# A change to a kernel

A Trainium2 kernel in Tile. Each change is traced through the code before it is run; then its result is given, and at the end why.

## The inputs

From the reference program:

~~~python
kernel_name = 'mk_sandwich_d2_jaxref_r8_1cc07a'
~~~

The reference program's inputs, by name, type and shape:

~~~text
L0_attn_hidden_states: float32 [4, 512, 512]
L0_attn_Wq: float32 [512, 512]
L0_attn_Wkv: float32 [512, 32]
L0_attn_Wo: float32 [512, 512]
L0_ffn_q_scales: float32 [512, 16]
L0_ffn_q_vals: int32 [512, 16, 32]
L0_ffn_bias: float32 [512]
L1_attn_Wq: float32 [4096, 512]
L1_attn_Wkr: float32 [512, 512]
L1_attn_Wdk: float32 [512, 512]
L1_attn_Wupk: float32 [512, 512]
L1_attn_Wupv: float32 [1024, 512]
L1_attn_Wo: float32 [512, 4096]
L1_ffn_w_gate: float32 [8, 170, 64]
L1_ffn_w_up: float32 [8, 170, 64]
L1_ffn_w_down: float32 [8, 64, 170]
~~~

## The kernel

This version passes the check below.

~~~python
from contextlib import ExitStack
import numpy as np
import concourse.bass as bass
import concourse.tile as tile
from concourse import mybir
from concourse.masks import make_identity
F32 = mybir.dt.float32
F32R = mybir.dt.float32r
F16 = mybir.dt.float16
BF = mybir.dt.bfloat16
I32 = mybir.dt.int32
AF = mybir.ActivationFunctionType
ALU = mybir.AluOpType
AX = mybir.AxisListType
PSUM = bass.MemoryType.PSUM
DRAM = bass.MemoryType.DRAM
B, S, D = 4, 512, 512
NT = B * S // 128
KC = D // 128
NEG = -1e30
def oct_signs():
    t = np.zeros((8, 8, 8), np.int64)
    t[0, 0, 0] = 1
    for i in range(1, 8):
        t[0, i, i] = t[i, 0, i] = 1
        t[i, i, 0] = -1
    for a, b, c in ((1, 2, 3), (1, 4, 5), (1, 7, 6), (2, 4, 6), (2, 5, 7), (3, 4, 7), (3, 6, 5)):
        for x, y, z in ((a, b, c), (b, c, a), (c, a, b)):
            t[x, y, z] = 1
            t[y, x, z] = -1
    return t
SIGN = oct_signs()
def f(ap):
    return ap.bitcast(F32)
class Ctx:
    pass
def make_consts(tc, nc, pool, aps):
    c = Ctx()
    c.ident = pool.tile([128, 128], F32, name="ident")
    make_identity(nc, c.ident)
    c.mask = pool.tile([128, 512], F32, name="mask")
    nc.sync.dma_start(c.mask, aps["c_mask"])
    c.ident_b = pool.tile([128, 128], BF, name="ident_b")
    nc.vector.tensor_copy(c.ident_b, c.ident)
    c.maskT_b = pool.tile([128, 4, 128], BF, name="maskT_b")
    c.aps = aps
    c.mhalf = pool.tile([128, 1], F32, name="mhalf")
    nc.vector.memset(c.mhalf, -0.5)
    return c
def load_split(nc, pool, raws, name, src, shape, eng):
    h = pool.tile(shape, F32R, name=name + "_h")
    l = pool.tile(shape, F32R, name=name + "_l")
    nc.gpsimd.dma_start(h, src)
    n = shape[1]
    for i in range(n):
        raw = raws.tile([128] + shape[2:], F32, name="raw", tag="raw")
        nc.sync.dma_start(raw, src[:, i])
        eng.tensor_tensor(l[:, i], raw, f(h[:, i]), ALU.subtract)
    return h, l
def ln_small(nc, c, pool, src):
    st = pool.tile([128, 6], F32, name="ln_st", tag="ln_st")
    nc.vector.bn_stats(st, src)
    mv = pool.tile([128, 2], F32, name="ln_mv", tag="ln_mv")
    nc.vector.bn_aggr(mv, st)
    ve = pool.tile([128, 1], F32, name="ln_ve", tag="ln_ve")
    nc.vector.tensor_scalar(ve, mv[:, 1:2], 1e-5, None, ALU.add)
    rs = pool.tile([128, 1], F32, name="ln_rs", tag="ln_rs")
    c.last_pow = nc.gpsimd.tensor_tensor(rs, ve, c.mhalf, ALU.pow)
    nm = pool.tile([128, 1], F32, name="ln_nm", tag="ln_nm")
    nc.vector.scalar_tensor_tensor(nm, mv[:, 0:1], -1.0, rs, ALU.mult, ALU.mult)
    return rs, nm
def ln_apply(nc, dst, src, rs, nm):
    nc.vector.tensor_scalar(dst, src, rs, nm, ALU.mult, ALU.add)
def transpose_split(nc, c, ps_pool, src, dst_h, dst_l):
    ps = ps_pool.tile([128, KC, 128], F32, name="mm", tag="mm")
    for k in range(KC):
        nc.tensor.transpose(ps[:, k, :], src[:, bass.ts(k, 128)], c.ident)
    nc.scalar.copy(dst_h, ps)
    nc.vector.tensor_tensor(dst_l, ps, f(dst_h), ALU.subtract)
def mm3(nc, ps, lh, ll, rh, rl, ks):
    n = len(ks)
    for j, k in enumerate(ks):
        nc.tensor.matmul(ps, lh(k), rh(k), start=(j == 0), stop=False)
        nc.tensor.matmul(ps, lh(k), rl(k), start=False, stop=False)
        nc.tensor.matmul(ps, ll(k), rh(k), start=False, stop=(j == n - 1))
def add_norm(nc, c, sm, pool, y, x, name, **kw):
    rs, nm = ln_small(nc, c, sm, y)
    o = pool.tile([128, D], F32, name=name, tag=name, **kw)
    nc.scalar.activation(o, y, AF.Identity, bias=nm, scale=rs)
    nc.gpsimd.tensor_tensor(o, o, x, ALU.add)
    return o
class Gens:
    def __init__(self):
        self.q = []
    def add(self, *gs):
        self.q += gs
    def step(self, n=1):
        for _ in range(n):
            if not self.q:
                return
            g = self.q.pop(0)
            try:
                next(g)
                self.q.append(g)
            except StopIteration:
                pass
    def drain(self):
        while self.q:
            self.step()
def r3(a):
    return a.rearrange("(k p) o -> p k o", p=128)
class A1:
    def __init__(self, tc, nc, c, aps, o_d, xtp, P):
        self.tc, self.nc, self.c, self.aps, self.o_d, self.xtp = tc, nc, c, aps, o_d, xtp
        self.wqp = P(name="a1wq", bufs=1)
        self.qp = P(name="a1q", bufs=2)
        self.wp = P(name="a1w", bufs=1)
        self.sm = P(name="a1sm", bufs=6)
        self.tmp = P(name="a1tmp", bufs=2)
        self.jp = P(name="a1j", bufs=2)
        self.pp = P(name="a1p", bufs=1)
        self.ox = P(name="a1ox", bufs=2)
        self.op = P(name="a1o", bufs=1)
        self.dp = P(name="a1d", bufs=4, space=DRAM)
        self.mmp = P(name="a1mm", bufs=2, space=PSUM)
        self.psS = P(name="a1psS", bufs=3, space=PSUM)
        self.psT = P(name="a1psT", bufs=2, space=PSUM)
        self.psO = P(name="a1psO", bufs=1, space=PSUM)
        self.vx, self.ot = {}, {}
    def load_x(self, b):
        self.x = []
        if b == 0:
            xs = self.op.tile([128, 4, D], F32, name="ot", tag="ot")
            for t in range(4):
                self.nc.sync.dma_start(xs[:, t], self.aps["x"][bass.ts(t, 128), :])
                self.x.append(xs[:, t])
            return
        for t in range(4):
            x = self.tmp.tile([128, D], F32, name="x", tag="x", bufs=2)
            self.nc.sync.dma_start(x, self.aps["x"][bass.ts(b * 4 + t, 128), :])
            self.x.append(x)
    def setup(self):
        nc, aps, wp = self.nc, self.aps, self.wp
        raw = self.pp.tile([128, KC, 128], F32, name="pe", tag="pe1")
        nc.scalar.dma_start(raw, r3(aps["a0_wk"]))
        self.wk_h = self.wqp.tile([128, KC, 128], F32R, name="wk_h")
        self.wk_l = self.wqp.tile([128, KC, 128], F32R, name="wk_l")
        raw2 = self.pp.tile([128, KC, 512], F32, name="pe", tag="pe0")
        nc.scalar.dma_start(raw2, r3(aps["a0_wq"]))
        nc.scalar.copy(self.wk_h, raw)
        nc.vector.tensor_tensor(self.wk_l, raw, f(self.wk_h), ALU.subtract)
        self.wq_h = self.wqp.tile([128, KC, 512], F32R, name="wq_h")
        self.wq_l = self.wqp.tile([128, KC, 512], F32R, name="wq_l")
        for k in range(KC):
            nc.scalar.copy(self.wq_h[:, k], raw2[:, k])
            nc.vector.tensor_tensor(self.wq_l[:, k], raw2[:, k], f(self.wq_h[:, k]), ALU.subtract)
    def setup_consts(self):
        nc, aps, wp = self.nc, self.aps, self.wp
        self.KS = []
        for i in range(2):
            pair = []
            for two in range(2):
                k = wp.tile([128, 512], F32R, name=f"KS{i}{two}")
                nc.gpsimd.memset(f(k), 0.0)
                nc.gpsimd.dma_start(k[48 + 64 * two:64 + 64 * two], aps["c_ks"])
                pair.append(k)
            self.KS.append(pair)
        nc.gpsimd.dma_start(self.c.maskT_b, aps["c_maskT"])
        self.zero = wp.tile([4, 512], F32, name="zero")
        nc.gpsimd.memset(self.zero, 0.0)
        self.QS = []
        for m in range(4):
            q = wp.tile([128, 4, 512], F32R, name=f"QS{m}")
            nc.gpsimd.dma_start(q[48:64], aps["c_qs"][0, m])
            nc.gpsimd.dma_start(q[112:128], aps["c_qs"][1, m])
            self.QS.append(q)
    def front(self, b):
        nc, c = self.nc, self.c
        xt_h = self.xtp.tile([128, KC, S], F32R, name="xt_h", tag="xt_h")
        xt_l = self.xtp.tile([128, KC, S], F32R, name="xt_l", tag="xt_l")
        self.xt = xt_h, xt_l
        xns = []
        for t in range(4):
            x = self.x[t]
            rs, nm = ln_small(nc, c, self.sm, x)
            xn = self.tmp.tile([128, D], F32, name="xn", tag="xn", bufs=3)
            ln_apply(nc, xn, x, rs, nm)
            xns.append(xn)
            if t >= 1:
                transpose_split(nc, c, self.mmp, xns[t - 1], xt_h[:, :, bass.ts(t - 1, 128)],
                                xt_l[:, :, bass.ts(t - 1, 128)])
                yield
        transpose_split(nc, c, self.mmp, xns[3], xt_h[:, :, bass.ts(3, 128)], xt_l[:, :, bass.ts(3, 128)])
        yield
        ps = self.mmp.tile([128, S], F32, name="mm", tag="mm")
        mm3(nc, ps, lambda k: self.wk_h[:, k], lambda k: self.wk_l[:, k],
            lambda k: xt_h[:, k], lambda k: xt_l[:, k], range(KC))
        for two in range(2):
            o = 64 * two
            ks = self.KS[b % 2][two]
            nc.scalar.activation(ks[o:o + 48], ps[o:o + 48], AF.Copy, scale=0.25)
            nc.vector.scalar_tensor_tensor(
                ks[o + 32:o + 48], ps[o + 32:o + 48], 0.25, f(ks[o + 32:o + 48]),
                ALU.mult, ALU.subtract)
        vt = self.qp.tile([32, S], F32, name="vt", tag="ql")
        nc.scalar.copy(vt, ps[32:64])
        yield
        psv = self.mmp.tile([128, 4, 32], F32, name="mmv", tag="mm")
        for t in range(4):
            nc.tensor.transpose(psv[:, t], vt[:, bass.ts(t, 128)], c.ident[:32, :32])
        vx = self.qp.tile([128, 4, 32], F32, name="vx", tag="vx")
        nc.gpsimd.memset(vx, 1.0)
        nc.vector.tensor_copy(vx[:, :, 0:16], psv[:, :, 16:32])
        self.vx[b] = vx
        yield
    def qproj(self, b, m):
        nc = self.nc
        xt_h, xt_l = self.xt
        ps = self.mmp.tile([128, S], F32, name="mm", tag="mm")
        mm3(nc, ps, lambda k: self.wq_h[:, k, bass.ts(m, 128)],
            lambda k: self.wq_l[:, k, bass.ts(m, 128)],
            lambda k: xt_h[:, k], lambda k: xt_l[:, k], range(KC))
        qh = self.qp.tile([128, S], F32R, name="qh", tag="qh")
        nc.scalar.copy(qh, ps)
        ql = self.qp.tile([128, S], F32R, name="ql", tag="ql")
        nc.vector.tensor_tensor(ql, ps, f(qh), ALU.subtract)
        dh = self.dp.tile([128, S], F32, name="qh_d", tag="qh_d")
        nc.sync.dma_start(dh, f(qh))
        dl = self.dp.tile([128, S], F32, name="ql_d", tag="ql_d")
        nc.sync.dma_start(dl, f(ql))
        vh = dh.rearrange("(pr two r) t -> two r pr t", two=2, r=16)
        vl = dl.rearrange("(pr two r) t -> two r pr t", two=2, r=16)
        for two in range(2):
            o = 64 * two
            nc.sync.dma_start(f(self.QS[m][o:o + 16]), vh[two])
            nc.sync.dma_start(f(self.QS[m][o + 16:o + 32]), vl[two])
            nc.sync.dma_start(f(self.QS[m][o + 32:o + 48]), vh[two])
            if b > 0:
                nc.sync.dma_start(f(self.QS[m][o + 58:o + 59]), self.zero)
    def max_head(self, b, m, j):
        nc = self.nc
        ks = self.KS[b % 2][j % 2]
        if j == 0:
            self.mn = self.sm.tile([128, 4, 8], F32, name="mn", tag="mn", bufs=2)
        mn = self.mn
        pr, two = j // 2, j % 2
        both = None
        for qb in range(4):
            nk = 128 * (qb + 1)
            nn = max(nk, 256)
            if qb == 1:
                ps = both[:, 256:]
            else:
                ps = self.psS.tile([128, 512], F32, name="ps", tag="ps")
                both = ps
            nc.tensor.matmul(ps[:, :nn], self.QS[m][:, pr, bass.ts(qb, 128)],
                             ks[:, :nn], start=True, stop=True)
            jk = self.jp.tile([128, 512], BF, name="jk", tag="jk")
            nc.vector.tensor_tensor_reduce(
                out=jk[:, :nk], in0=ps[:, :nk], in1=self.c.mask[:, 384 - 128 * qb:512],
                scale=-1.0, scalar=3e38, op0=ALU.add, op1=ALU.min,
                accum_out=mn[:, qb, two * 4 + pr:two * 4 + pr + 1])
    def max_end(self, m, mn):
        nc = self.nc
        pm = self.mmp.tile([8, 4, 128], F32, name="mm", tag="mm")
        for qb in range(4):
            nc.tensor.transpose(pm[:, qb], mn[:, qb], self.c.ident)
        mt = self.sm.tile([8, S], F32R, name="mt", tag="mt", bufs=2)
        nc.scalar.copy(mt, pm.rearrange("a b c -> a (b c)"))
        for two in range(2):
            r = 64 * two + 58
            nc.sync.dma_start(f(self.QS[m][r:r + 1]), f(mt[4 * two:4 * two + 4]))
    def exp_piece(self, b, m, j):
        nc, c = self.nc, self.c
        vx = self.vx[b]
        two, kb = j // 4, j % 4
        ks = self.KS[b % 2][two]
        if kb == 0:
            self.po = self.psO.tile([128, S], F32, name="po", tag="po")
        po = self.po
        pe = self.pp.tile([128, 4, 512 - 128 * kb], F32, name="pe", tag=f"pe{kb}")
        for qb in range(kb, 4):
            ps = self.psT.tile([128, 4, 128], F32, name="pt", tag="pt")
            nc.tensor.matmul(ps, ks[:, bass.ts(kb, 128)],
                             self.QS[m][:, :, bass.ts(qb, 128)],
                             start=True, stop=(qb != kb))
            if qb == kb:
                nc.tensor.matmul(ps, c.ident_b, c.maskT_b, start=False, stop=True)
            nc.scalar.activation(pe[:, :, bass.ts(qb - kb, 128)], ps, AF.Exp)
        return lambda: self.pv_piece(b, m, two, kb, pe, po, vx)
    def pv_piece(self, b, m, two, kb, pe, po, vx):
        nc = self.nc
        for hh in range(4):
            nc.tensor.matmul(po[32 * hh:32 * hh + 32, 128 * kb:512], vx[:, kb, :],
                             pe[:, hh], start=(kb == 0), stop=(kb == 3),
                             tile_position=(0, 32 * hh))
        if kb < 3:
            return None
        oxt = self.ox.tile([128, S], F32, name="oxt", tag="oxt")
        nc.scalar.copy(oxt, po)
        return lambda: self.o_piece(b, m, two, oxt)
    def o_piece(self, b, m, two, oxt):
        nc = self.nc
        if m == 0 and two == 0:
            self.ot[b] = self.op.tile([128, 4, D], F32, name="ot", tag="ot")
        ot = self.ot[b]
        ps = self.mmp.tile([128, 4, 4, 32], F32, name="mm", tag="mm")
        for t in range(4):
            nc.tensor.transpose(ps[:, t].rearrange("p a b -> p (a b)"), oxt[:, bass.ts(t, 128)], self.c.ident)
        ri = self.sm.tile([128, 4, 4, 1], F32, name="ri", tag="ri")
        nc.vector.reciprocal(ri, ps[:, :, :, 16:17])
        g = m * 2 + two
        nc.vector.tensor_tensor(
            ot[:, :, bass.ts(g, 64)].rearrange("p t (h d) -> p t h d", d=16),
            ps[:, :, :, 0:16], ri.to_broadcast([128, 4, 4, 16]), ALU.mult)
        if g == 7:
            nc.gpsimd.dma_start(self.o_d[b].rearrange("(t p) d -> p t d", p=128), ot)
        return None
    def begin(self):
        self.load_x(0)
        self.setup()
        fr = self.front(0)
        for _ in range(4):
            next(fr)
        with self.tc.issue_after(self.c.last_pow.ins):
            self.setup_consts()
        for _ in fr:
            pass
        self.load_x(1)
        for m in range(4):
            self.qproj(0, m)
    def run(self, extra):
        LAG = 11
        pend = []
        ends = None
        total = 32 * B
        for u in range(total + LAG + 4):
            i, j = u // 8, u % 8
            if j == 4:
                r, b = (i + 2) % 4, (i + 2) // 4
                if 1 <= b < B:
                    if r == 0:
                        for _ in self.front(b):
                            pass
                        if b + 1 < B:
                            self.load_x(b + 1)
                    self.qproj(b, r)
            if u < total:
                self.max_head(i // 4, i % 4, j)
            if ends is not None:
                self.max_end(*ends)
                ends = None
            if u < total and j == 7:
                ends = i % 4, self.mn
            todo, pend = pend, []
            v = u - LAG
            nxt = self.exp_piece(v // 32, (v // 8) % 4, v % 8) if 0 <= v < total else None
            extra(u)
            for fn in todo:
                r_ = fn()
                if r_ is not None:
                    pend.append(r_)
            if nxt is not None:
                pend.append(nxt)
class A2:
    def __init__(self, tc, nc, c, aps, o_d, x2_d, xt_d, k_d, v_d, xtp, P):
        self.tc, self.nc, self.c, self.aps, self.xtp = tc, nc, c, aps, xtp
        self.o_d, self.x2_d, self.xt_d, self.k_d, self.v_d = o_d, x2_d, xt_d, k_d, v_d
        self.wp = P(name="a2w", bufs=1, side="right")
        self.tmp = P(name="a2tmp", bufs=2, side="right")
        self.op = P(name="a2o", bufs=2, side="right")
        self.sm = P(name="a2sm", bufs=6, side="right")
        self.mmp = None
        self.xt = {}
    def setup1(self):
        nc, aps, wp = self.nc, self.aps, self.wp
        self.wo_h = wp.tile([128, KC, 512], F32R, name="wo_h")
        self.wo_l = wp.tile([128, KC, 512], F32R, name="wo_l")
        self.w0_h = wp.tile([128, KC, 512], F32R, name="w0_h")
        self.w0_l = wp.tile([128, KC, 512], F32R, name="w0_l")
        self.b0 = wp.tile([128, 512], F32, name="b0")
        nc.sync.dma_start(self.b0, aps["f0_b"])
        for k in range(KC):
            raw = self.tmp.tile([128, 512], F32, name="xn1", tag="xn", bufs=3)
            nc.sync.dma_start(raw, r3(aps["a0_wo"])[:, k])
            nc.scalar.copy(self.wo_h[:, k], raw)
            nc.gpsimd.tensor_tensor(self.wo_l[:, k], raw, f(self.wo_h[:, k]), ALU.subtract)
            yield
        for k in range(KC):
            qv = self.tmp.tile([128, 512], I32, name="x1", tag="x1", bufs=3)
            nc.sync.dma_start(qv, aps["f0_q"][bass.ts(k, 128), :])
            qs = self.tmp.tile([128, 512], F32, name="xn1", tag="xn", bufs=3)
            nc.sync.dma_start(qs, aps["f0_s"][bass.ts(k, 128), :])
            w = self.tmp.tile([128, 512], F32, name="x2", tag="x2", bufs=2)
            nc.vector.scalar_tensor_tensor(w, qv, -128.0, qs, ALU.add, ALU.mult)
            nc.scalar.copy(self.w0_h[:, k], w)
            nc.gpsimd.tensor_tensor(self.w0_l[:, k], w, f(self.w0_h[:, k]), ALU.subtract)
            yield
    def open2(self, P):
        self.wp2 = P(name="a2w2", bufs=1)
        self.xp = P(name="a2x", bufs=1)
        self.ev = P(name="a2e", bufs=3)
        self.tr = P(name="a2t", bufs=2)
    def setup2(self):
        nc, aps, wp = self.nc, self.aps, self.wp2
        self.W = {}
        n_ = 0
        for nm, n in (("wdk", 512), ("wkr", 512), ("wupk", 512), ("wupv", 1024)):
            h = wp.tile([128, KC, n], F32R, name=nm + "_h")
            l = wp.tile([128, KC, n], F32R, name=nm + "_l")
            src = r3(aps["a1_" + nm])
            for k in range(KC):
                for o in range(0, n, 512):
                    cs = bass.ds(o, 512)
                    raw = self.tr.tile([128, 512], F32, name="rp_a", tag="rp_a")
                    nc.sync.dma_start(raw, src[:, k, cs])
                    nc.scalar.copy(h[:, k, cs], raw)
                    eng = nc.gpsimd if k % 2 else nc.vector
                    eng.tensor_tensor(l[:, k, cs], raw, f(h[:, k, cs]), ALU.subtract)
            self.W[nm] = h, l
        self.cosk = wp.tile([128, S], F32, name="cosk")
        nc.sync.dma_start(self.cosk, aps["c_cosk"])
        self.sink = wp.tile([128, S], F32, name="sink")
        nc.sync.dma_start(self.sink, aps["c_sink"])
    def post(self, b, t):
        nc, c = self.nc, self.c
        T = b * 4 + t
        ot = self.tmp.tile([128, D], F32, name="po_ot", tag="po_ot", bufs=1)
        nc.gpsimd.dma_start(ot, self.o_d[b][bass.ts(t, 128), :])
        xr = self.tmp.tile([128, D], F32, name="xr", tag="xr", bufs=2)
        nc.gpsimd.dma_start(xr, self.aps["x"][bass.ts(T, 128), :])
        yield
        oth = self.op.tile([128, KC, 128], F32R, name="oth", tag="oth")
        otl = self.op.tile([128, KC, 128], F32R, name="otl", tag="otl")
        transpose_split(nc, c, self.mmp, ot, oth, otl)
        yield
        y = self.mmp.tile([128, D], F32, name="mm", tag="mm")
        mm3(nc, y, lambda k: oth[:, k], lambda k: otl[:, k],
            lambda k: self.wo_h[:, k], lambda k: self.wo_l[:, k], range(KC))
        x1 = add_norm(nc, c, self.sm, self.tmp, y, xr, "x1", bufs=3)
        rs, nm = ln_small(nc, c, self.sm, x1)
        xn = self.tmp.tile([128, D], F32, name="xn1", tag="xn", bufs=3)
        ln_apply(nc, xn, x1, rs, nm)
        yield
        yield
        yield
        yield
        x1h = self.op.tile([128, KC, 128], F32R, name="x1h", tag="oth")
        x1l = self.op.tile([128, KC, 128], F32R, name="x1l", tag="otl")
        transpose_split(nc, c, self.mmp, xn, x1h, x1l)
        yield
        y = self.mmp.tile([128, D], F32, name="mm", tag="mm")
        mm3(nc, y, lambda k: x1h[:, k], lambda k: x1l[:, k],
            lambda k: self.w0_h[:, k], lambda k: self.w0_l[:, k], range(KC))
        yb = self.tmp.tile([128, D], F32, name="yb", tag="yb", bufs=1)
        nc.vector.tensor_tensor(yb, y, self.b0, ALU.add)
        x2 = add_norm(nc, c, self.sm, self.tmp, yb, x1, "x2", bufs=2)
        nc.gpsimd.dma_start(self.x2_d[bass.ts(T, 128), :], x2)
        rs, nm = ln_small(nc, c, self.sm, x2)
        xn = self.tmp.tile([128, D], F32, name="xn2", tag="xn", bufs=3)
        ln_apply(nc, xn, x2, rs, nm)
        yield
        yield
        yield
        yield
        if t == 0:
            self.xt[b] = (self.xtp.tile([128, KC, S], F32R, name="xt_h", tag="xt_h"),
                          self.xtp.tile([128, KC, S], F32R, name="xt_l", tag="xt_l"))
        xt = self.xt[b]
        ts = bass.ts(t, 128)
        transpose_split(nc, c, self.mmp, xn, xt[0][:, :, ts], xt[1][:, :, ts])
        yield
        if t == 3:
            for i in range(2):
                nc.sync.dma_start(self.xt_d[i][b], f(xt[i]))
    def store_k(self, b, gp, off, h, l):
        for i, t in enumerate((h, l)):
            for hf in range(2):
                self.nc.sync.dma_start(
                    self.k_d[i][b][2 * gp:2 * gp + 2, 64 * hf + off:64 * hf + off + 32, :],
                    f(t[64 * hf:64 * hf + 64]))
    def proj(self, b):
        nc = self.nc
        xt_h, xt_l = self.xt[b]
        ct_h = self.xp.tile([128, KC, S], F32R, name="ct_h", tag="ct_h")
        ct_l = self.xp.tile([128, KC, S], F32R, name="ct_l", tag="ct_l")
        def dm(nm, m, xh, xl):
            wh, wl = self.W[nm]
            ps = self.mmp.tile([128, S], F32, name="mm", tag="mm")
            mm3(nc, ps, lambda k: wh[:, k, bass.ts(m, 128)], lambda k: wl[:, k, bass.ts(m, 128)],
                lambda k: xh[:, k], lambda k: xl[:, k], range(KC))
            return ps
        def hl():
            return (self.ev.tile([128, S], F32R, name="ev_h", tag="ev_h"),
                    self.ev.tile([128, S], F32R, name="ev_l", tag="ev_l"))
        for m in range(KC):
            ps = dm("wdk", m, xt_h, xt_l)
            nc.scalar.copy(ct_h[:, m], ps)
            nc.vector.tensor_tensor(ct_l[:, m], ps, f(ct_h[:, m]), ALU.subtract)
            yield
        for gp in range(4):
            ps = dm("wkr", gp, xt_h, xt_l)
            h, l = hl()
            rope(nc, self.tr, h, l, ps, self.cosk, self.sink)
            self.store_k(b, gp, 0, h, l)
            yield
        for gp in range(4):
            ps = dm("wupk", gp, ct_h, ct_l)
            h, l = hl()
            nc.scalar.copy(h, ps)
            nc.vector.tensor_tensor(l, ps, f(h), ALU.subtract)
            self.store_k(b, gp, 32, h, l)
            yield
        wuv_h, wuv_l = self.W["wupv"]
        for t in range(4):
            for hf in range(2):
                ps = self.mmp.tile([128, S], F32, name="mm", tag="mm")
                mm3(nc, ps, lambda k: ct_h[:, k, bass.ts(t, 128)], lambda k: ct_l[:, k, bass.ts(t, 128)],
                    lambda k: wuv_h[:, k, bass.ts(hf, 512)], lambda k: wuv_l[:, k, bass.ts(hf, 512)],
                    range(KC))
                h, l = hl()
                nc.scalar.copy(h, ps)
                nc.vector.tensor_tensor(l, ps, f(h), ALU.subtract)
                for i, e in enumerate((h, l)):
                    nc.sync.dma_start(
                        self.v_d[i][b][4 * hf:4 * hf + 4, :, t, :].rearrange("g p d -> p g d"),
                        f(e.rearrange("p (g d) -> p g d", g=4)))
                yield
    def run(self):
        live = []
        for b in range(B):
            for n, _ in enumerate(self.proj(b)):
                P = b * 20 + n + 4
                if P % 20 in (0, 3, 6, 9) and P // 20 + 1 < B:
                    live.append(self.post(P // 20 + 1, (P % 20) // 3))
                if P == 4:
                    live += [self.post(1, 0), self.post(1, 1)]
                for g in list(live):
                    try:
                        next(g)
                    except StopIteration:
                        live.remove(g)
def rope(nc, tmp, dst_h, dst_l, ps, cos, sin):
    a = tmp.tile([128, S], F32, name="rp_a", tag="rp_a")
    nc.vector.tensor_tensor(a, ps, cos, ALU.mult)
    r = tmp.tile([128, S], F32, name="rp_b", tag="rp_b")
    nc.vector.tensor_tensor(r[0:64], ps[64:128], sin[0:64], ALU.mult)
    nc.vector.tensor_tensor(r[64:128], ps[0:64], sin[64:128], ALU.mult)
    nc.gpsimd.tensor_tensor(a, a, r, ALU.add)
    nc.scalar.copy(dst_h, a)
    nc.gpsimd.tensor_tensor(dst_l, a, f(dst_h), ALU.subtract)
def phase_b(tc, nc, c, aps, xt_d, k_d, v_d, acc, P, expand):
    if True:
        cp = P(name="bc", bufs=1)
        wqp = P(name="bwq", bufs=4)
        wop = P(name="bwo", bufs=6)
        raws = P(name="braw", bufs=2)
        xp = P(name="bx", bufs=2)
        kvp = P(name="bkv", bufs=2)
        qp = P(name="bq", bufs=6)
        tmp = P(name="bt", bufs=1)
        sp = P(name="bs", bufs=8)
        pp = P(name="bp", bufs=3)
        op = P(name="bo", bufs=2)
        sm = P(name="bsm", bufs=8)
        mmp = P(name="bmm", bufs=2, space=PSUM)
        psS = P(name="bS", bufs=3, space=PSUM)
        psT = P(name="bT", bufs=2, space=PSUM)
        psO = P(name="bO", bufs=1, space=PSUM)
        cosq = cp.tile([128, S], F32, name="cosq")
        nc.sync.dma_start(cosq, aps["c_cosq"])
        sinq = cp.tile([128, S], F32, name="sinq")
        nc.sync.dma_start(sinq, aps["c_sinq"])
        W = {}
        X = {}
        KV = {}
        Q = {}
        def load_w(which, g, j):
            h = 4 * g + j
            pool = wqp if which == "q" else wop
            src = aps["a1_wq"][h] if which == "q" else aps["a1_wo"][h]
            wh = pool.tile([128, 512], F32R, name="w_h", tag="w_h")
            wl = pool.tile([128, 512], F32R, name="w_l", tag="w_l")
            nc.gpsimd.dma_start(wh, src)
            raw = raws.tile([128, 512], F32, name="raw", tag="raw")
            nc.sync.dma_start(raw, src)
            nc.gpsimd.tensor_tensor(wl, raw, f(wh), ALU.subtract)
            W[which, h] = wh, wl
        def load_x(u):
            b = u % 4
            xh = xp.tile([128, KC, S], F32R, name="xh", tag="xh")
            xl = xp.tile([128, KC, S], F32R, name="xl", tag="xl")
            nc.sync.dma_start(f(xh), xt_d[0][b])
            nc.sync.dma_start(f(xl), xt_d[1][b])
            X[u] = xh, xl
        def load_kv(u):
            g, b = u // 4, u % 4
            ts = []
            for i, nm in enumerate(("kh", "kl")):
                t = kvp.tile([128, S], F32R, name=nm, tag=nm)
                nc.sync.dma_start(f(t), k_d[i][b][g])
                ts.append(t)
            for i, nm in enumerate(("vh", "vl")):
                t = kvp.tile([128, 4, 128], F32R, name=nm, tag=nm)
                nc.sync.dma_start(f(t), v_d[i][b][g])
                ts.append(t)
            KV[u] = ts
        def qproj(u, j):
            h = 4 * (u // 4) + j
            wh, wl = W["q", h]
            xh, xl = X[u]
            ps = mmp.tile([128, S], F32, name="mm", tag="mm")
            mm3(nc, ps, lambda k: wh[:, bass.ts(k, 128)], lambda k: wl[:, bass.ts(k, 128)],
                lambda k: xh[:, k], lambda k: xl[:, k], range(KC))
            qh = qp.tile([128, S], F32R, name="qh", tag="qh")
            ql = qp.tile([128, S], F32R, name="ql", tag="ql")
            rope(nc, tmp, qh, ql, ps, cosq, sinq)
            Q[u, j] = qh, ql
        PS = {}
        def score(u, qb, j):
            kh, kl = KV[u][:2]
            qh, ql = Q[u, j]
            nk = 128 * (qb + 1)
            nn = max(nk, 256)
            ps = psS.tile([128, 512], F32, name="ps", tag="ps")
            qs = bass.ts(qb, 128)
            nc.tensor.matmul(ps[:, :nn], qh[:, qs], kh[:, :nn], start=True, stop=False)
            nc.tensor.matmul(ps[:, :nn], qh[:, qs], kl[:, :nn], start=False, stop=False)
            nc.tensor.matmul(ps[:, :nn], ql[:, qs], kh[:, :nn], start=False, stop=True)
            s = sp.tile([128, 512], F32, name="s", tag="s")
            mn = sm.tile([128, 1], F32, name="mn", tag="mn")
            nc.vector.tensor_tensor_reduce(
                out=s[:, :nk], in0=ps[:, :nk], in1=c.mask[:, 384 - 128 * qb:512],
                scale=-1.0, scalar=3e38, op0=ALU.add, op1=ALU.min, accum_out=mn)
            l = sm.tile([128, 1], F32, name="l", tag="l")
            nc.scalar.activation(s[:, :nk], s[:, :nk], AF.Exp, bias=mn, scale=-1.0, accum_out=l)
            r = sm.tile([128, 1], F32, name="r", tag="r")
            nc.vector.reciprocal(r, l)
            nc.gpsimd.tensor_tensor(s[:, :nk], s[:, :nk], r.to_broadcast([128, nk]), ALU.mult)
            PS[u, qb, j] = s
        O = {}
        PT = {}
        def trans(u, qb, kb):
            pt = psT.tile([128, 4, 128], F32, name="pt", tag="pt")
            for j in range(4):
                nc.tensor.transpose(pt[:, j], PS[u, qb, j][:, bass.ts(kb, 128)], c.ident)
            ph = pp.tile([128, 4, 128], F32R, name="ph", tag="ph")
            pl = pp.tile([128, 4, 128], F32R, name="pl", tag="pl")
            nc.scalar.copy(ph, pt)
            nc.vector.tensor_tensor(pl, pt, f(ph), ALU.subtract)
            PT[u, qb, kb] = ph, pl
        def pv(u, qb, kb):
            vh, vl = KV[u][2:]
            ph, pl = PT.pop((u, qb, kb))
            if kb == 0:
                O[u, qb] = psO.tile([128, 4, 128], F32, name="po", tag="po")
            po = O[u, qb]
            nc.tensor.matmul(po, vh[:, kb], ph, start=(kb == 0), stop=False)
            nc.tensor.matmul(po, vh[:, kb], pl, start=False, stop=False)
            nc.tensor.matmul(po, vl[:, kb], ph, start=False, stop=(kb == qb))
            if kb == qb:
                oh = op.tile([128, 4, 128], F32R, name="oh", tag="oh")
                ol = op.tile([128, 4, 128], F32R, name="ol", tag="ol")
                nc.scalar.copy(oh, po)
                nc.vector.tensor_tensor(ol, po, f(oh), ALU.subtract)
                O[u, qb] = oh, ol
        def oproj(u, qb):
            g, b = u // 4, u % 4
            oh, ol = O.pop((u, qb))
            y = mmp.tile([128, D], F32, name="mm", tag="mm")
            mm3(nc, y, lambda j: oh[:, j], lambda j: ol[:, j],
                lambda j: W["o", 4 * g + j][0], lambda j: W["o", 4 * g + j][1], range(4))
            a = acc[:, b * 4 + qb]
            if g == 0:
                nc.vector.tensor_copy(a, y)
            else:
                nc.vector.tensor_tensor(a, y, a, ALU.add)
        NU = 8 * B
        for j in range(4):
            load_w("q", 0, j)
        load_x(0)
        load_kv(0)
        for j in range(4):
            qproj(0, j)
        for j in range(4):
            load_w("o", 0, j)
        load_x(1)
        load_kv(1)
        pvq = []
        for p in range(NU * 16 + 12):
            G, j = p // 4, p % 4
            u, qb = G // 4, G % 4
            if p % 16 == 4 and u + 1 < NU and u > 0:
                load_kv(u + 1)
            if p % 16 == 15 and u + 2 < NU:
                load_x(u + 2)
            if u % 4 == 3 and u // 4 < 7:
                if p % 16 == 12:
                    for jj in range(4):
                        load_w("o", u // 4 + 1, jj)
            if p % 2 == 0:
                next(expand, None)
            if u < NU:
                score(u, qb, j)
            if j == 1 and u + 1 < NU:
                if (u + 1) % 4 == 0:
                    pass
                qproj(u + 1, qb)
                if (u + 1) % 4 == 3 and u // 4 < 7:
                    load_w("q", u // 4 + 1, qb)
            todo, pvq = pvq, []
            G1 = G - 1
            if 0 <= G1 < NU * 4 and j <= G1 % 4:
                trans(G1 // 4, G1 % 4, j)
                pvq.append((G1 // 4, G1 % 4, j))
            for t in todo:
                pv(*t)
            G2 = G - 2
            if j == 3 and 0 <= G2 < NU * 4:
                oproj(G2 // 4, G2 % 4)
HF = 1360
OT = 11
class Tern:
    def __init__(self, tc, nc, aps, m_d, sc):
        self.nc, self.aps, self.m_d, self.sc = nc, aps, m_d, sc
        self.src = []
    def compute(self, tp, dp, mmp):
        nc, sc = self.nc, self.sc
        ones = tp.tile([128, 128], F32, name="ones")
        nc.vector.memset(ones, 1.0)
        for i, nm in enumerate(("f1_g", "f1_u", "f1_d")):
            w = tp.tile([128, 680], F32, name="tw", tag="tw")
            nc.sync.dma_start(w, self.aps[nm])
            ab = tp.tile([128, 680], F32, name="tab", tag="tab")
            s1 = tp.tile([128, 1], F32, name="s1", tag="s1")
            nc.scalar.activation(ab, w, AF.Abs, accum_out=s1)
            ps = mmp.tile([128, 1], F32, name="mm", tag="mm")
            nc.tensor.matmul(ps, ones, s1, start=True, stop=True)
            nc.vector.tensor_scalar(sc[:, i:i + 1], ps, 1.0 / (128 * 680), None, ALU.mult)
            hs = tp.tile([128, 1], F32, name="hs", tag="hs")
            nc.vector.tensor_scalar(hs, sc[:, i:i + 1], 0.5, None, ALU.mult)
            nh = tp.tile([128, 1], F32, name="nh", tag="nh")
            nc.vector.tensor_scalar(nh, sc[:, i:i + 1], -0.5, None, ALU.mult)
            nc.vector.tensor_scalar(ab, w, hs, None, ALU.is_gt)
            tpm = tp.tile([128, 2, 680], F32R, name="tpm", tag="tpm")
            nc.vector.scalar_tensor_tensor(tpm[:, 1], w, nh, ab, ALU.is_lt, ALU.subtract)
            nc.vector.tensor_scalar(tpm[:, 0], f(tpm[:, 1]), -1.0, None, ALU.mult)
            src = dp.tile([2, 128, 680], F32, name=f"t_d{i}")
            nc.sync.dma_start(src.rearrange("s p e -> p s e"), f(tpm))
            self.src.append(src)
            yield
    def expand(self):
        for i in range(3):
            n_in, n_out = (64, 170) if i < 2 else (170, 64)
            v = self.src[i].rearrange("s p e -> s (p e)").rearrange("s (j a b) -> s j a b", j=8, a=n_in)
            for ii in range(8):
                for k in range(8):
                    sg = SIGN[k ^ ii, ii, k]
                    self.nc.sync.dma_start(
                        self.m_d[i][n_in * ii:n_in * ii + n_in, n_out * k:n_out * k + n_out],
                        v[0 if sg > 0 else 1, k ^ ii])
                    yield
def phase_c(tc, nc, c, aps, acc, x2_d, m_d, sc, out, P):
    if True:
        wp = P(name="cw", bufs=1)
        xp = P(name="cx", bufs=1)
        hp = P(name="ch", bufs=1)
        tmp = P(name="ct", bufs=2)
        sm = P(name="csm", bufs=6)
        mmp = P(name="cmm", bufs=2, space=PSUM)
        gup = P(name="cgu", bufs=3, space=PSUM)
        su = wp.tile([128, 1], F32, name="su")
        nc.vector.tensor_tensor(su, sc[:, 1:2], sc[:, 2:3], ALU.mult)
        wg, wu = [], []
        for k in range(KC):
            for lst, i, nm in ((wg, 0, "wg"), (wu, 1, "wu")):
                t = wp.tile([128, HF], F32R, name=f"{nm}{k}")
                nc.sync.dma_start(f(t), m_d[i][bass.ts(k, 128), :])
                lst.append(t)
        wd = []
        for o in range(OT):
            r = min(128, HF - 128 * o)
            t = wp.tile([128, D], F32R, name=f"wd{o}")
            nc.sync.dma_start(f(t[:r]), m_d[2][128 * o:128 * o + r, :])
            wd.append(t)
        X = {}
        def front(b):
            xh = xp.tile([128, KC, S], F32R, name="xh", tag="xh")
            xl = xp.tile([128, KC, S], F32R, name="xl", tag="xl")
            for t in range(4):
                x = tmp.tile([128, D], F32, name="x", tag="x")
                nc.sync.dma_start(x, x2_d[bass.ts(b * 4 + t, 128), :])
                a = acc[:, b * 4 + t]
                rs, nm = ln_small(nc, c, sm, a)
                tt = tmp.tile([128, D], F32, name="an_t", tag="an_t")
                nc.scalar.activation(tt, a, AF.Identity, bias=nm, scale=rs)
                nc.gpsimd.tensor_tensor(a, tt, x, ALU.add)
                rs, nm = ln_small(nc, c, sm, a)
                xn = tmp.tile([128, D], F32, name="xn", tag="xn")
                ln_apply(nc, xn, a, rs, nm)
                transpose_split(nc, c, mmp, xn, xh[:, :, bass.ts(t, 128)], xl[:, :, bass.ts(t, 128)])
            X[b] = xh, xl
        def gateup(b, o):
            xh, xl = X[b]
            r = min(128, HF - 128 * o)
            pss = []
            for w in (wg, wu):
                ps = gup.tile([128, S], F32, name="gu", tag="gu")
                for k in range(KC):
                    nc.tensor.matmul(ps[:r], w[k][:, 128 * o:128 * o + r], xh[:, k], start=(k == 0), stop=False)
                    nc.tensor.matmul(ps[:r], w[k][:, 128 * o:128 * o + r], xl[:, k], start=False, stop=(k == KC - 1))
                pss.append(ps)
            sl = tmp.tile([128, S], F32, name="sl", tag="sl")
            nc.scalar.activation(sl[:r], pss[0][:r], AF.Silu, scale=sc[:r, 0:1])
            hf = tmp.tile([128, S], F32, name="hf", tag="hf")
            nc.vector.scalar_tensor_tensor(hf[:r], pss[1][:r], su[:r], sl[:r], ALU.mult, ALU.mult)
            hh = hp.tile([128, S], F32R, name=f"hh{o}")
            hl = hp.tile([128, S], F32R, name=f"hl{o}")
            nc.scalar.copy(hh[:r], hf[:r])
            nc.vector.tensor_tensor(hl[:r], hf[:r], f(hh[:r]), ALU.subtract)
            return hh, hl
        def down(b, t, hs):
            ps = mmp.tile([128, D], F32, name="mm", tag="mm")
            for o in range(OT):
                r = min(128, HF - 128 * o)
                hh, hl = hs[o]
                nc.tensor.matmul(ps, hh[:r, bass.ts(t, 128)], wd[o][:r], start=(o == 0), stop=False)
                nc.tensor.matmul(ps, hl[:r, bass.ts(t, 128)], wd[o][:r], start=False, stop=(o == OT - 1))
            x4 = add_norm(nc, c, sm, tmp, ps, acc[:, b * 4 + t], "x4")
            nc.sync.dma_start(out[bass.ts(b * 4 + t, 128), :], x4)
        front(0)
        for b in range(B):
            hs = [gateup(b, o) for o in range(OT)]
            if b + 1 < B:
                front(b + 1)
            for t in range(4):
                down(b, t, hs)
def mega(tc, nc, aps, out):
    with ExitStack() as top:
        def pools(es):
            def P(**k):
                if k.get("space") is not DRAM:
                    k["reuse_waits"] = "tile"
                return es.enter_context(tc.tile_pool(**k))
            return P
        P = pools(top)
        cp = P(name="const", bufs=1)
        dp = P(name="dram", bufs=1, space=DRAM)
        c = make_consts(tc, nc, cp, aps)
        sc = cp.tile([128, 3], F32, name="sc")
        x2_d = dp.tile([B * S, D], F32, name="x2_d")
        o_d = [dp.tile([S, D], F32, name=f"o_d{b}") for b in range(B)]
        xt_d = [[dp.tile([128, KC, S], F32, name=f"xt{i}{b}") for b in range(B)] for i in range(2)]
        k_d = [[dp.tile([8, 128, S], F32, name=f"k{i}{b}") for b in range(B)] for i in range(2)]
        v_d = [[dp.tile([8, 128, 4, 128], F32, name=f"v{i}{b}") for b in range(B)] for i in range(2)]
        m_d = [dp.tile([512, HF] if i < 2 else [HF, 512], F32, name=f"m_d{i}") for i in range(3)]
        tern = Tern(tc, nc, aps, m_d, sc)
        with ExitStack() as e2:
            P2 = pools(e2)
            xtp = P2(name="xt", bufs=1)
            with ExitStack() as e1:
                P1 = pools(e1)
                a1 = A1(tc, nc, c, aps, o_d, xtp, P1)
                a1.begin()
                with ExitStack() as et:
                    tp = pools(et)(name="tern", bufs=1, side="right")
                    for _ in tern.compute(tp, dp, a1.mmp):
                        pass
                a2 = A2(tc, nc, c, aps, o_d, x2_d, xt_d, k_d, v_d, xtp, P2)
                a2.mmp = a1.mmp
                early = Gens()
                early.add(a2.setup1())
                posts = Gens()
                def extra(u):
                    if u >= 20 and u % 4 == 0:
                        early.step(1)
                    if u == 94:
                        early.drain()
                        posts.add(a2.post(0, 0), a2.post(0, 1))
                    if u == 116:
                        posts.drain()
                        posts.add(a2.post(0, 2), a2.post(0, 3))
                    posts.step(1)
                a1.run(extra)
                posts.drain()
            a2.open2(P2)
            a2.mmp = P2(name="a2mm", bufs=8, space=PSUM)
            a2.setup2()
            a2.run()
        with ExitStack() as e3:
            P3 = pools(e3)
            acc = P3(name="acc", bufs=1).tile([128, NT, D], F32, name="acc")
            with ExitStack() as eb:
                phase_b(tc, nc, c, aps, xt_d, k_d, v_d, acc, pools(eb), tern.expand())
            with ExitStack() as ec:
                phase_c(tc, nc, c, aps, acc, x2_d, m_d, sc, out, pools(ec))
def rne12(x):
    b = np.ascontiguousarray(x, np.float32).view(np.uint32).astype(np.uint64)
    b = (b + 0x7FF + ((b >> 12) & 1)) & 0xFFFFF000
    return b.astype(np.uint32).view(np.float32)
def shape_consts():
    c = {}
    p = np.arange(128)
    j = np.arange(512)
    c["c_mask"] = np.where((j[None, :] - 384) <= p[:, None], 0.0, NEG).astype(np.float32)
    c["c_maskT"] = np.ascontiguousarray(np.broadcast_to(
        np.where(p[:, None] <= p[None, :], 0.0, NEG).astype(np.float32)[:, None, :], (128, 4, 128)))
    start = 2.0 ** (-2.0 ** (-(np.log2(32) - 3)))
    sl = np.array([start ** (i + 1) for i in range(32)], np.float32)
    sh = rne12(sl)
    slo = (sl - sh).astype(np.float32)
    t = np.arange(512)
    qs = np.zeros((32, 16, 512), np.float32)
    for qb in range(4):
        on = (t // 128 == qb)
        qs[:, 2 * qb] = sh[:, None] * on
        qs[:, 2 * qb + 1] = slo[:, None] * on
    aq = (-sl[:, None].astype(np.float64) * (t % 128 - 64)[None, :])
    ah = rne12(aq.astype(np.float32))
    qs[:, 8] = ah
    qs[:, 9] = (aq - ah).astype(np.float32)
    inv = (1.0 / 10000.0 ** (np.arange(0, 128, 2, dtype=np.float32) / 128)).astype(np.float32)
    fr = np.outer(np.arange(512, dtype=np.float32), inv).astype(np.float32)
    cos, sin = np.cos(fr).T.astype(np.float32), np.sin(fr).T.astype(np.float32)
    sc = np.float32(1.0) / np.sqrt(np.float32(128))
    c["c_cosq"] = np.concatenate([cos, cos]) * sc
    c["c_sinq"] = np.concatenate([-sin, sin]) * sc
    c["c_cosk"] = np.concatenate([cos[:32]] * 4)
    c["c_sink"] = np.concatenate([-sin[:32]] * 2 + [sin[:32]] * 2)
    c["c_qs"] = np.ascontiguousarray(qs.reshape(4, 4, 2, 16, 512).transpose(2, 0, 3, 1, 4))
    ks = np.zeros((16, 512), np.float32)
    for qb in range(4):
        ks[2 * qb] = ks[2 * qb + 1] = t - 128 * qb - 64
    ks[8] = ks[9] = ks[10] = 1.0
    c["c_ks"] = ks
    return c
def layout(inp):
    g = {k: np.asarray(v) for k, v in inp.items()}
    a = {}
    C = np.ascontiguousarray
    a["x"] = C(g["L0_attn_hidden_states"].reshape(B * S, D))
    a["a0_wq"] = C(g["L0_attn_Wq"])
    wkv = g["L0_attn_Wkv"]
    wk = np.zeros((512, 128), np.float32)
    for o in (0, 16, 32, 64, 80, 96):
        wk[:, o:o + 16] = wkv[:, :16]
    wk[:, 48:64] = wkv[:, 16:]
    a["a0_wk"] = wk
    a["a0_wo"] = C(g["L0_attn_Wo"].reshape(4, 4, 2, 16, 512).transpose(0, 2, 1, 3, 4).reshape(512, 512))
    a["f0_q"] = C(g["L0_ffn_q_vals"].reshape(512, 512).T)
    a["f0_s"] = C(np.repeat(g["L0_ffn_q_scales"], 32, axis=1).T)
    a["f0_b"] = C(np.broadcast_to(g["L0_ffn_bias"], (128, 512)))
    a["a1_wdk"] = C(g["L1_attn_Wdk"].T)
    perm = lambda w: C(w.reshape(4, 2, 2, 32, 512).transpose(0, 2, 1, 3, 4).reshape(512, 512).T)
    a["a1_wkr"] = perm(g["L1_attn_Wkr"])
    a["a1_wupk"] = perm(g["L1_attn_Wupk"])
    a["a1_wupv"] = C(g["L1_attn_Wupv"].T)
    a["a1_wq"] = C(g["L1_attn_Wq"].reshape(32, 128, 4, 128).transpose(0, 3, 2, 1).reshape(32, 128, 512))
    a["a1_wo"] = C(g["L1_attn_Wo"].reshape(512, 32, 128).transpose(1, 2, 0))
    tr = lambda w: C(w.transpose(0, 2, 1).reshape(128, 680))
    a["f1_g"] = tr(g["L1_ffn_w_gate"])
    a["f1_u"] = tr(g["L1_ffn_w_up"])
    a["f1_d"] = tr(g["L1_ffn_w_down"])
    a.update(shape_consts())
    return a
def kernel(**inputs):
    import concourse.bacc as bacc
    from concourse.bass_utils import run_bass_kernel_spmd
    arrays = layout(inputs)
    nc = bacc.Bacc("TRN2", target_bir_lowering=False, num_devices=1)
    aps = {n: nc.dram_tensor("in_" + n, a.shape, mybir.dt.from_np(a.dtype), kind="ExternalInput").ap()
           for n, a in arrays.items()}
    out = nc.dram_tensor("out", (B * S, D), F32, kind="ExternalOutput").ap()
    with tile.TileContext(nc, schedule_with_timeline_sim=True) as tc:
        mega(tc, nc, aps, out)
    r = run_bass_kernel_spmd(nc, [{"in_" + n: a for n, a in arrays.items()}], core_ids=[0])
    return r.results[0]["out"].reshape(B, S, D)
~~~

## The check

Each version is built for the chip and then run in the instruction-level simulator with its race detector on. The run must end, and the outputs must be finite and agree with the reference within bounds. A version can fail by a data race, a semaphore race, a deadlock, NaN or inf, wrong values, a read of memory that it has not written, or a refusal by the build. The simulator fills memory that was never written with NaN and refuses most reads of bytes that still belong to an earlier tile. Tile gives a tile its slot at its first write; tiles of one tag take their slots in the order in which the code first writes them, while other ready work may be reordered; a deadlock over slots is found when the kernel is built.

## Change 1, to the kernel above

~~~diff
--- before.py
+++ after.py
@@ -40,9 +40,6 @@
     make_identity(nc, c.ident)
     c.mask = pool.tile([128, 512], F32, name="mask")
     nc.sync.dma_start(c.mask, aps["c_mask"])
-    c.ident_b = pool.tile([128, 128], BF, name="ident_b")
-    nc.vector.tensor_copy(c.ident_b, c.ident)
-    c.maskT_b = pool.tile([128, 4, 128], BF, name="maskT_b")
     c.aps = aps
     c.mhalf = pool.tile([128, 1], F32, name="mhalf")
     nc.vector.memset(c.mhalf, -0.5)
@@ -165,7 +162,6 @@
                 nc.gpsimd.dma_start(k[48 + 64 * two:64 + 64 * two], aps["c_ks"])
                 pair.append(k)
             self.KS.append(pair)
-        nc.gpsimd.dma_start(self.c.maskT_b, aps["c_maskT"])
         self.zero = wp.tile([4, 512], F32, name="zero")
         nc.gpsimd.memset(self.zero, 0.0)
         self.QS = []
@@ -283,10 +279,12 @@
             ps = self.psT.tile([128, 4, 128], F32, name="pt", tag="pt")
             nc.tensor.matmul(ps, ks[:, bass.ts(kb, 128)],
                              self.QS[m][:, :, bass.ts(qb, 128)],
-                             start=True, stop=(qb != kb))
+                             start=True, stop=True)
+            nc.scalar.activation(pe[:, :, bass.ts(qb - kb, 128)], ps, AF.Exp)
             if qb == kb:
-                nc.tensor.matmul(ps, c.ident_b, c.maskT_b, start=False, stop=True)
-            nc.scalar.activation(pe[:, :, bass.ts(qb - kb, 128)], ps, AF.Exp)
+                nc.gpsimd.affine_select(
+                    out=pe[:, :, 0:128], in_=pe[:, :, 0:128], compare_op=ALU.is_ge, fill=0.0,
+                    base=0, pattern=[[0, 4], [1, 128]], channel_multiplier=-1)
         return lambda: self.pv_piece(b, m, two, kb, pe, po, vx)
     def pv_piece(self, b, m, two, kb, pe, po, vx):
         nc = self.nc
@@ -903,8 +901,6 @@
     p = np.arange(128)
     j = np.arange(512)
     c["c_mask"] = np.where((j[None, :] - 384) <= p[:, None], 0.0, NEG).astype(np.float32)
-    c["c_maskT"] = np.ascontiguousarray(np.broadcast_to(
-        np.where(p[:, None] <= p[None, :], 0.0, NEG).astype(np.float32)[:, None, :], (128, 4, 128)))
     start = 2.0 ** (-2.0 ** (-(np.log2(32) - 3)))
     sl = np.array([start ** (i + 1) for i in range(32)], np.float32)
     sh = rne12(sl)
~~~

### Trace

1. The diff by hunks.
   - `make_consts`: drops `ident_b` and `maskT_b` from the bufs=1 pool "const".
   - `setup_consts`: drops the gpsimd DMA from `aps["c_maskT"]`.
   - `exp_piece`: the score matmul into the "pt" PSUM tile gets `stop=True`, the mask matmul goes, and the Exp comes next. For `qb == kb` a gpsimd `affine_select` then runs in place on `pe[:, :, 0:128]`.
   - `shape_consts`: drops the array `c_maskT`.

2. Do removed names have readers left? `ident_b` and `maskT_b` were read only by the removed matmul. `c_maskT` was read only by the removed DMA, and `aps` is built from `arrays.items()`. No name dangles, and SBUF use shrinks.

3. Is the matmul group still whole? Each "pt" tile now receives one matmul with `start=True, stop=True`, writing [128, 4, 128] fp32, or 2048 bytes: one bank. The PSUM page of the Trainium skill says a first matmul clears the bits and overwrites, so no stale sum is added. Exp then reads the whole tile behind a Tile dependency.

4. Does the select keep the right half? The partition p is the key inside block kb, and the free index i is the query inside block qb = kb. The expression is 0 + 0·h + i − p, kept where it is ≥ 0, so keys up to the query stay and later keys become 0.0. `c_maskT` had zero at `p[:, None] <= p[None, :]`, the same triangle. The pattern `[[0, 4], [1, 128]]` spans 4×128, which matches the slice.

5. Is the operand legal on gpsimd? `pe` comes from `self.pp`, an SBUF pool, and is F32. GpSimd never touches the PSUM tile here.

6. Is the select ordered? At kb=0, qb=0, Exp writes columns 0:128 of each head row and the select rewrites them. For qb=1, 2, 3 Exp writes 128:256, 256:384 and 384:512. At kb=2 only qb=2 (0:128, selected) and qb=3 (128:256) run; at kb=3 only qb=3 runs, with width 128. `pv_piece` reads `pe[:, hh]` over the whole width, so it depends on both writers. The accesses are all to one Tile tile, whose RAW and WAW edges are tracked. No unordered pair appears.

7. Can the gpsimd queue block on itself? The select waits on an Exp, which waits on a matmul whose inputs are earlier `QS` and `KS` writes. Neighbouring gpsimd work, such as the `pow` in `ln_small`, does not feed that matmul from a later position in program order. The "pe0" slot is released by the PV matmuls of the previous piece with that tag, which come earlier. No cycle appears.

8. What does Exp now receive at masked places? Row pair 2·qb gives slope·(k − 128·qb − 64), and rows 8 and 9 give −slope·(q%128 − 64). Together they give slope·(k − q), which is positive for k > q. Row 58 adds the negated maximum from `max_head`, whose input has `c.mask` added, so that maximum covers k ≤ q only. It does not bound a future key.

9. How large is that? `start` is 2^(−2^(−2)) = 2^(−0.25) ≈ 0.841, and `sl[0]` is 0.841. The `c_qs` reshape to (m, pr, two, …) puts head 0 at m=0, pr=0, two=0. Take unit u=11, v=0: b=0, m=0, two=0, kb=qb=0. For q=0 the only allowed key is 0, so the maximum is s(0,0). At k=127 the bias is 0.841·127 ≈ 106.8, plus the content difference s(0,127) − s(0,0). fp32 exp overflows above about 88.7, so the content difference would have to fall below −18 to avoid it. Keys 106 to 127 all have a bias near or above the limit for q=0, and further query rows do too.

10. Does the old code meet this? The removed matmul added −1e30 before the Exp, so these places gave exp(−1e30) = 0. Nothing now stands between the score and `nc.scalar.activation(pe[...], ps, AF.Exp)`.

11. Does the infinity reach an output? The select replaces by position rather than multiplying by zero, so `pe` holds 0.0 there before PV. The final values would therefore agree. Yet Exp writes inf into `pe` in SBUF, and `affine_select` takes that inf as `in_`. The stated failure list includes inf without limiting it to the final tensor. The Trainium skill does not say how a finite check treats a value selected away.

12. Weighing: ordering, legality, triangle and dependencies close. The remaining fault is overflow in the first diagonal Exp for head 0, effectively certain for ordinary normalised inputs. The forecast is that inf turns up on the way at u=11; the pass case is that only the outputs are tested for finiteness.

Verdict before the run: it produces NaN or inf (chance of passing: 29 in 100).

### Result

The version produced NaN or inf.

~~~text
NonfiniteError: dt.float32@pt_681_set:[[512, 128], [1, 512]]_acted has 252 nonfinite elements, 0.384521484375%
~~~

## Trying a fix

Step 9 found this fault. The message's `pt` is the score tile and `_acted` the output of `AF.Exp`; its shape, 512 by 128, makes 65536 elements, of which 252 are 0.3845 percent. The repair must bound diagonal scores before Exp without changing allowed ones.

~~~diff
--- before.py
+++ after.py
@@ -281,4 +281,6 @@
                              self.QS[m][:, :, bass.ts(qb, 128)],
                              start=True, stop=True)
+            if qb == kb:
+                nc.vector.tensor_scalar(ps, ps, 60.0, None, ALU.min)
             nc.scalar.activation(pe[:, :, bass.ts(qb - kb, 128)], ps, AF.Exp)
             if qb == kb:
~~~

Allowed scores have their row maximum subtracted and stay near or below zero, so a cap of 60 leaves them alone; exp(60) is about 1e26, finite in fp32, and the select replaces it. Blocks off the diagonal hold only allowed keys. The new VectorE step has one fp32 PSUM input, takes no new memory, and Tile orders it between matmul and Exp. The remaining risk is the select itself, whose output the first run may not have compared. Chance of passing: 88 in 100.

The patched version passed the check.

The pass confirms that a bound before Exp removes the nonfinite result, and that the select with `fill=0.0` gives outputs within bounds; the patched version was not run on a chip. The patch cures the fault and keeps the change's removals. It gives up a direct path from the diagonal matmul to Exp, since VectorE now stands between them. `score` in `phase_b` masks before its Exp and needs no mend.

## Why change 1 failed

The deciding rule comes from the check's message: a nonfinite activation result is refused, even where a later instruction would overwrite it. Before the change, `nc.tensor.matmul(ps, c.ident_b, c.maskT_b, start=False, stop=True)` added about −1e30 at future keys, so their exponentials were 0.

On a chip the select may replace every inf by 0.0; not run.

The trace in hindsight. Steps 8 to 10 decided it, and they hold. Recounted, 0.841·106 ≈ 89.1 exceeds the limit and 0.841·105 ≈ 88.3 does not, so bias alone predicts 22·23/2 = 253 overflows for head 0, one off the reported count; content terms likely shift the edge. The first run settles step 11's doubt: an inf in the activation output is itself refused. That the tile belongs to u=11 stays likely, since the message names no unit. The patched version bears out step 4's triangle: with a finite Exp the outputs agree. Step 11's claim about final values after an inf is not run.

To carry over. When a causal mask moves from before an Exp to after it, check whether the subtracted maximum bounds the masked scores too. With a position bias that grows towards future keys, compute the largest exponent against the fp32 limit.
